# A change to a kernel

A Trainium2 kernel in raw Bass. Each change is traced through the code before it is run; then its result is given, and at the end why.

## The inputs

From the reference program:

~~~python
kernel_name = 'mk_conv_seq_d2_conv_nhwc256_r2_77eefb'
~~~

The reference program's inputs, by name, type and shape:

~~~text
x: float32 [2, 128, 128, 128]
L0_conv_n1_g: float32 [128]
L0_conv_n1_b: float32 [128]
L0_conv_n2_g: float32 [128]
L0_conv_n2_b: float32 [128]
L0_conv_w1: float32 [2, 8, 16, 16]
L0_conv_b1: float32 [2, 8, 16]
L0_conv_w2: float32 [2, 8, 16, 16]
L0_conv_b2: float32 [2, 8, 16]
L0_conv_mw1: float32 [128, 512]
L0_conv_mb1: float32 [512]
L0_conv_mw2: float32 [512, 128]
L0_conv_mb2: float32 [128]
L1_conv_n1_g: float32 [128]
L1_conv_n1_b: float32 [128]
L1_conv_n2_g: float32 [128]
L1_conv_n2_b: float32 [128]
L1_conv_w1: float32 [2, 8, 16, 16]
L1_conv_b1: float32 [2, 8, 16]
L1_conv_w2: float32 [2, 8, 16, 16]
L1_conv_b2: float32 [2, 8, 16]
L1_conv_mw1: float32 [128, 512]
L1_conv_mb1: float32 [512]
L1_conv_mw2: float32 [512, 128]
L1_conv_mb2: float32 [128]
~~~

## The kernel

This version passes the check below. Parts that the changes do not touch are left out, as marked.

~~~python
from contextlib import ExitStack
import numpy as np
import concourse.bass as bass
from concourse import mybir
F32 = mybir.dt.float32
F32R = mybir.dt.float32r
I32 = mybir.dt.int32
ALU = mybir.AluOpType
ACT = mybir.ActivationFunctionType
P = 128
IMAGES, LAYERS = 2, 2
H = W = C = 128
HALF = C // 2
BLOCK = 16
BLOCKS = HALF // BLOCK
LATENT = 4 * C
CHUNKS = LATENT // P
KWS = W // 2
ROWS = 4
TILES = H // ROWS
TOK = ROWS * W
GROUP = 4
CGROUPS = C // GROUP
BATCHES = KWS // GROUP
UNITS = 2 * BATCHES + 2
LN_EPS = 1e-5
LAM = 0.01
DC = float(np.sqrt(H * W))
MAGIC = float(0x5F3759DF - 2 ** 22 - 2 ** 30)
STEPS = [(layer, image) for layer in range(LAYERS) for image in range(IMAGES)]
LAG = 2
PAIRS = TILES // 2
RS = PAIRS + LAG
BATCH = (2, 4, 4, 5, 5, 5, 5, 2)
PRO_POOL = (1, 2, 2, 2, 2, 2, 2, 0)
PRO_ACT = (1, 2, 2, 3, 3, 3, 2, 1)
CHAIN = 12
MASKS = 3 * BLOCKS
CONSTS = 7 * P + MASKS
EVEN = KWS + 1
PB = 8
R_DVE = 20
EARLY = 13
SOON = 24
V_DVE = SOON // 2 + 2
V_ACT = CGROUPS - V_DVE
R_POOL0 = TILES - R_DVE
ROW0_BATCH = 4
Z_DVE0 = TILES - sum(PRO_ACT) - sum(PRO_POOL)
SPEC_IN = 16 * 6
RAW_IN = MLP_IN = 16 * 2
X_CREDIT = 2
def row_of():
    h = np.arange(P)
    h[:HALF], h[HALF] = np.arange(1, HALF + 1), 0
    return h
# ... lines 57 to 59 left out
    turn = 2 * np.pi / P
# ... lines 61 to 80 left out
class Chain:
    def __init__(self, eng, sem):
        self.eng, self.sem, self.base, self.trip, self.n = eng, sem, 0, None, 0
    def add(self, ins):
        ins.then_inc(self.sem, 1)
        self.n += 1
    def settle(self):
        at = self.base + self.n
        self.eng.wait_ge(self.sem, at if self.trip is None else self.trip * self.per + at)
    def enter(self, trip, per, first):
        self.base, self.n, self.trip, self.per = self.base + self.n - first * per, 0, trip, per
    def leave(self, end):
        assert self.n == self.per, self.n
        self.base, self.n, self.trip = self.base + end * self.per, 0, None
def afno(nc, x, consts, params, out):
    ctx = ExitStack()
    with ctx:
        top = [(nc.sbuf_base + 63) // 64 * 64]
        def at(name, shape, offset, dtype=F32):
            return nc.alloc_sbuf_tensor_at(name, shape, dtype, offset=offset)
        def size(shape):
            return int(np.prod(shape[1:])) * 4
        def sb(name, shape, dtype=F32):
            offset = top[0]
            top[0] = (offset + size(shape) + 31) // 32 * 32
            return at(name, shape, offset, dtype)
        def sem(name):
            return ctx.enter_context(nc.semaphore(name))
# ... lines 109 to 120 left out
        def rows_of(s):
            return paired[s % 2]
        def spec_of(s):
            return spectra[(s + 1) % 2]
        def y_of(s):
            return columns_of[s % 2]
        def v_of(s):
            return paired[(s + 1) % 2]
        def resid_of(s):
            return arena[s % 2]
        cst = sb("cst", [P, CONSTS])
        FW, FH, IH, DE, DO, IDENT, REVERSE = (cst[:, i * P:(i + 1) * P] for i in range(7))
# ... lines 133 to 145 left out
        stats = sb("stats", [P, 2, 4 * ROWS, 3])
        rstd = sb("rstd", [P, 2, 4 * ROWS])
# ... lines 148 to 164 left out
        xnext = at("xnext", [P, 4, ROWS, C], o); o += size(xnext.shape)
        gz = at("gz", [P, 4, ROWS, C], o); o += size(gz.shape)
        hn = at("hn", [P, 2, ROWS, C], o); o += size(hn.shape)
        hth = at("hth", [P, 2, TOK], o, F32R); o += size(hth.shape)
        htl = at("htl", [P, 2, TOK], o, F32R); o += size(htl.shape)
        gel = at("gel", [P, 2, CHUNKS, TOK], o); o += size(gel.shape)
        mw1h = at("mw1h", [P, LATENT], o, F32R); o += size(mw1h.shape)
        mw1l = at("mw1l", [P, LATENT], o, F32R); o += size(mw1l.shape)
        mw2 = at("mw2", [P, CHUNKS, C], o); o += size(mw2.shape)
        mb2rep = at("mb2rep", [P, C], o); o += size(mb2rep.shape)
        shift = at("shift", [P, 2, 4 * ROWS], o); o += size(shift.shape)
        assert o <= work_end
        o = arena_at[1]
        pst = at("pst", [P, TILES * ROWS, 3], o); o += size(pst.shape)
        prs = at("prs", [P, TILES * ROWS], o); o += size(prs.shape)
        pnm = at("pnm", [P, TILES * ROWS], o); o += size(pnm.shape)
        pva = at("pva", [P, PB * ROWS], o); o += size(pva.shape)
        pn0 = at("pn0", [P, PB * ROWS], o); o += size(pn0.shape)
        ps = ctx.enter_context(nc.psum_tensor("ps", [P, 8, 512], F32))
        between = nc.dram_tensor("between", [IMAGES, H, W, C], F32).ap()
        aside = nc.dram_tensor("aside", [IMAGES, TILES, W, ROWS, C], F32).ap()
# ... lines 186 to 189 left out
        st_pro, z_dve, z_act, z_pool, gz_done, r_done, r_dve = (
            sem(n) for n in ("st_pro", "z_dve", "z_act", "z_pool", "gz_done", "r_done", "r_dve"))
# ... lines 192 to 196 left out
        ih_mm, v_act, v_dve = sem("ih_mm"), sem("v_act"), sem("v_dve")
        mlp_w, mlp_b_mm, mlp_b = sem("mlp_w"), sem("mlp_b_mm"), sem("mlp_b")
        iw_mm, h2_done, rs_done = sem("iw_mm"), sem("h2_done"), sem("rs_done")
        iw_soon = sem("iw_soon")
        hn_done, t_mm, hi_out, lo_out = sem("hn_done"), sem("t_mm"), sem("hi_out"), sem("lo_out")
        f1_mm, gelu_out, f2_mm, x_out, mb2_done, z_new = (
            sem("f1_mm"), sem("gelu_out"), sem("f2_mm"), sem("x_out"), sem("mb2_done"), sem("z_new"))
        xn_in = [sem(f"xn_in{i}") for i in range(4)]
        x_st = [sem(f"x_st{i}") for i in range(2)]
        row0_in, row0_st = sem("row0_in"), sem("row0_st")
        early_st, late_st = sem("early_st"), sem("late_st")
        gz_st = [sem(f"gz_st{i}") for i in range(4)]
        resid_in = [sem(f"resid_in{i}") for i in range(3)]
        dve_own, pool_own = sem("dve_own"), sem("pool_own")
        source = [x[0], x[1], between[0], between[1]]
        target = [between[0], between[1], out[0], out[1]]
        def tile_of(j, r):
            t = 2 * j + r // 2
            return t * -1 + (TILES - 1) if r % 2 else t
        def rows(dram, h0, n):
            return dram[bass.ds(h0, n), :, :].rearrange("h w c -> w h c")
        def transfers(sp, dram, tile, j, r, done, row0, store):
            last = isinstance(j, int) and 4 * j + r == TILES - 1
            h0 = tile_of(j, r) * ROWS + (1 if r % 2 == 0 or last else 0)
            whole = [(rows(dram, h0, ROWS - last), tile[:, 1:] if last else tile, done)]
            if last:
                whole.append((rows(dram, 0, 1), tile[:, 0:1], row0))
            for far, near, signal in whole:
                sp.dma_start(far if store else near, near if store else far).then_inc(signal, 16)
        block = ctx.enter_context(nc.Block())
        def inverse_std(dve, chain, m2, v, y, t):
            chain.add(dve.tensor_scalar(v, m2, -0.5 / C, -0.5 * LN_EPS, ALU.mult, ALU.add))
            chain.settle()
            chain.add(dve.tensor_scalar(y.bitcast(I32), v.bitcast(I32), -0.5, MAGIC, ALU.mult, ALU.add))
            for _ in range(3):
                chain.settle()
                chain.add(dve.tensor_tensor(t, y, y, ALU.mult))
                chain.settle()
                chain.add(dve.tensor_tensor(t, t, v, ALU.mult))
                chain.settle()
                chain.add(dve.scalar_tensor_tensor(y, t, 1.5, y, ALU.add, ALU.mult))
            chain.settle()
        def spectrum_of(n):
            return n if isinstance(n, int) and n < 2 else n - 2
        def place(c):
            return c % HALF, c // HALF
        def evict_a(copy, s, q, cg, r):
            dst = spec_of(s)[:, :, q, :, bass.ds(GROUP * cg, GROUP)]
            return copy(dst, ps[:, 2 + r].rearrange("p (i k r) -> p k r i", i=GROUP, r=2))
        def pairs(row):
            return row.rearrange("p (t e) -> p t e", e=2)
        def zrow(s, h):
            return rows_of(s)[:, :, bass.ds(h, 1), :].rearrange("p t h e -> p t (h e)")
        RESID_IN = (16 * 4, 16 * 4, 16 * (TILES - 8))
        def by_row(tile):
            return tile.rearrange("p h (t e) -> p h t e", e=2)
        def ztile(s, h0):
            return rows_of(s)[:, :, bass.ds(h0, ROWS), :].rearrange("p t h e -> p h t e")
        def gains(g):
            return pairs(g).unsqueeze(1).to_broadcast([P, ROWS, C // 2, 2])
        def evict_v(copy, s, cg, r):
            n = GROUP // 2
            return copy(v_of(s)[:, bass.ds(n * cg, n), :, :], ps[:, r].rearrange("p (t e h) -> p t h e", t=n, e=2))
        @block.sync
        def _(sp):
            def load_spectral(layer):
                p = params[layer]
                sp.dma_start(wraw[0:HALF], p["blocks"][0:HALF]).then_inc(spec_in, 16)
                for j in range(2):
                    sp.dma_start(wraw[HALF:, :, j], p["blocks"][HALF:, :, 1 - j]).then_inc(spec_in, 16)
                sp.dma_start(vectors[:, 0:3, :], p["vectors"]).then_inc(spec_in, 16)
                b2 = p["b2"].unsqueeze(0).to_broadcast([P, 2, 2, HALF])
                sp.dma_start(b2rep[:, :, :, :], b2).then_inc(spec_in, 16)
                sp.dma_start(betarow[0:1, :], p["n1_b"]).then_inc(spec_in, 16)
            def load_gain(layer):
                sp.dma_start(gain1[:, :], params[layer]["n1_g"].to_broadcast([P, C])).then_inc(gain_in, 16)
            def load_raw(layer):
                sp.dma_start(mw1raw[:, :], params[layer]["mw1"]).then_inc(raw_in, 16)
                sp.dma_start(columns[:, :], params[layer]["columns"]).then_inc(raw_in, 16)
            def load_mlp(layer):
                p = params[layer]
                sp.dma_start(mw2[:, :, :], p["mw2"].rearrange("(m k) c -> k m c", m=CHUNKS)).then_inc(mlp_in, 16)
                sp.dma_start(mb2rep[:, :], p["mb2"].to_broadcast([P, C])).then_inc(mlp_in, 16)
            def load_first(b, a, n, h):
                sp.dma_start(first[:, a:a + n, :], rows(source[0], h, n)).then_inc(x_in[b], 16)
            at_row = [ROWS * sum(BATCH[:b]) for b in range(len(BATCH) + 1)]
            for b in range(len(BATCH)):
                lo, hi = at_row[b], at_row[b + 1]
                if lo <= HALF < hi:
                    load_first(b, lo, HALF - lo, lo + 1)
                    sp.dma_start(first[:, HALF, :], source[0][0]).then_inc(row0_in, 16)
                    load_first(b, HALF + 1, hi - HALF - 1, HALF + 1)
                else:
                    load_first(b, lo, hi - lo, lo + (lo < HALF))
            def slot_of(t):
                return 2 * t if t < TILES // 2 else 2 * (TILES - 1 - t) + 1
            turns = sorted(range(TILES), key=lambda t: 2 * t + 1 if t < R_POOL0 else t - R_POOL0)
            for t in turns:
                if t < R_POOL0:
                    sp.wait_ge(r_done, t + 1)
                else:
                    sp.wait_ge(r_dve, t - R_POOL0 + 1)
                sp.dma_start(aside[0, slot_of(t)], first[:, ROWS * t:ROWS * t + ROWS, :]).then_inc(
                    early_st if t < EARLY else late_st, 16)
            def put_aside(s, j, r):
                sp.wait_ge(r_done, R_POOL0 + TILES * s + 4 * j + r + 1)
                to = aside[(s + 1) % 2, bass.ds(4 * j + r, 1)].rearrange("t w h c -> w (t h) c")
                sp.dma_start(to, gz[:, r]).then_inc(gz_st[r], 16)
            for s, (layer, _) in enumerate(STEPS):
                last = s == len(STEPS) - 1
                if s:
                    for i in range(2):
                        sp.wait_ge(x_st[i], 16 * (TILES // 2) * s)
                    sp.wait_ge(row0_st, 16 * s)
                    for r in range(4):
                        sp.wait_ge(gz_st[r], 16 * (TILES // 4) * s)
# ... lines 313 to 315 left out
                load_raw(layer)
                sp.wait_ge(y_done, (UNITS + 1) * (s + 1))
                load_mlp(layer)
                if not last and STEPS[s + 1][0] != layer:
                    load_gain(layer + 1)
                    load_spectral(layer + 1)
                def load(j, r):
                    sp.wait_ge(r_done, R_POOL0 + TILES * s + 4 * j + r - 3)
                    transfers(sp, source[s + 1], xnext[:, r], j, r, xn_in[r], row0_in, False)
                def store(j, r):
                    sp.wait_ge(x_out, X_CREDIT + TILES * s + 4 * j + r + 1)
                    transfers(sp, target[s], xout[:, r % 2], j, r, x_st[r % 2], row0_st, True)
                if not last:
                    for r in range(4):
                        load(0, r)
                for n in range(TILES):
                    sp.wait_ge(ih_mm, CGROUPS * s + n + 1)
                    sp.dma_start(resid_of(s)[:, ROWS * n:ROWS * n + ROWS, :], aside[s % 2, n]).then_inc(
                        resid_in[min(n // 4, 2)], 16)
                if not last:
                    with sp.Fori(1, TILES // 4 - 1) as j:
                        for r in range(4):
                            store(j - 1, r)
                            load(j, r)
                            put_aside(s, j - 1, r)
                    for r in range(4):
                        store(TILES // 4 - 2, r)
                        load(TILES // 4 - 1, r)
                        put_aside(s, TILES // 4 - 2, r)
                    for r in range(4):
                        store(TILES // 4 - 1, r)
                    for r in range(4):
                        put_aside(s, TILES // 4 - 1, r)
                else:
                    with sp.Fori(0, TILES // 4 - 1) as j:
                        for r in range(4):
                            store(j, r)
                    for r in range(4):
                        store(TILES // 4 - 1, r)
            for i in range(2):
                sp.wait_ge(x_st[i], 16 * (TILES // 2) * len(STEPS))
            sp.wait_ge(row0_st, 16 * len(STEPS))
        @block.tensor
        def _(pe):
            def dc_bias(n):
                pe.wait_ge(spec_built, n + 1)
                if n:
                    pe.wait_ge(h2_done, TILES * IMAGES * n)
                for q in range(2):
                    mm = pe.matmul(ps[:, 7, q:q + 1], w1s[0:HALF, 0, q].rearrange("p r c -> p (r c)"),
                                   beta64[0:HALF, q:q + 1], start=(q == 0), stop=True, skip_group_check=True)
                mm.then_inc(dc_mm, 1)
            def evicted(s, cg):
                if s == 0:
                    pe.wait_ge(a_act, cg + 1)
                elif cg % 2:
                    pe.wait_ge(a_dve, CGROUPS // 2 * (s - 1) + cg // 2 + 1)
                else:
                    pe.wait_ge(a_act, CGROUPS + CGROUPS // 2 * (s - 1) + cg // 2 + 1)
            def dft_w(s):
                if s:
                    pe.wait_ge(z_new, TILES * s)
                else:
                    pe.wait_ge(z_dve, Z_DVE0)
                    pe.wait_ge(z_act, sum(PRO_ACT))
                    pe.wait_ge(z_pool, sum(PRO_POOL))
                for cg in range(CGROUPS):
                    if cg >= 4:
                        evicted(s, cg - 4)
                    for i in range(GROUP):
                        mm = pe.matmul(ps[:, 2 + cg % 4, P * i:P * i + P], rows_of(s)[:, (GROUP * cg + i) // 2, :, i % 2], FW,
                                       start=True, stop=True)
                    mm.then_inc(s1_mm, 1)
            def dft_h(s, n):
                g, q = spectrum_of(n), n % 2
                b = g // 2
                if g >= 2:
                    pe.wait_ge(g_out, 2 * BATCHES * s + g - 1)
                for i in range(GROUP):
                    mm = pe.matmul(ps[:, q, P * i:P * i + P],
                                   spec_of(s)[:, GROUP * b + i, q].rearrange("p r c -> p (r c)"), FH,
                                   start=True, stop=True)
                mm.then_inc(s2_mm, 1)
# ... lines 399 to 405 left out
                def both(dst, src, w_even, w_odd, start):
                    pe.matmul(dst[:, :, 0:EVEN], w_even, src[:, :, 0:EVEN], start=start, stop=True,
                              skip_group_check=True)
                    return pe.matmul(dst[:, :, EVEN:], w_odd, src[:, :, EVEN:], start=False, stop=True,
                                     skip_group_check=True)
# ... lines 411 to 425 left out
            def mix2(s, n):
                q, kws = n % 2, 1 if n in (2, 3) else GROUP
                pe.wait_ge(o_out, UNITS * s + n + 1)
                if n >= 2:
                    pe.wait_ge(v_out, UNITS * s + n - 1)
                for i in range(kws):
                    mm = pe.matmul(ps[:, 4 + q, P * i:P * i + P], osb[:, q, i, :],
                                   w2s[:, q].rearrange("p r c -> p (r c)"), start=True, stop=True)
                mm.then_inc(m2_mm, 1)
# ... lines 435 to 452 left out
            def edges(s):
                pe.wait_ge(t_edge, s + 1)
                for i, m in enumerate((REVERSE, IDENT)):
                    mm = pe.matmul(ps[:, 6, 0:2 * C], m, tedge[:, i].rearrange("p k c -> p (k c)"),
                                   start=(i == 0), stop=(i == 1))
                mm.then_inc(x_mm, 1)
            def turned(s, cg):
                if cg > SOON + 3:
                    pe.wait_ge(v_act, V_ACT * s + cg // 2 + 1 + (cg - SOON - 3) // 2)
                elif cg % 2:
                    pe.wait_ge(v_dve, V_DVE * s + cg // 2 + 1)
                else:
                    pe.wait_ge(v_act, V_ACT * s + cg // 2 + 1)
            def first_pair(s, a, b):
                if a == 0:
                    pe.wait_ge(h2_done, TILES * s)
                for cg in (b - 2, b - 1):
                    turned(s, cg)
                t = slice(GROUP // 2 * a, GROUP // 2 * b)
                for bank, m, h0 in ((6, DE, 0), (7, DO, H - ROWS)):
                    dst = ps[:, bank - (2 if a else 0), 0:ROWS * GROUP * (b - a)]
                    mm = pe.matmul(dst, m, v_of(s)[:, t, h0:h0 + ROWS, :], start=True, stop=True)
                mm.then_inc(iw_soon if a == 0 else iw_mm, 1)
# ... lines 476 to 489 left out
            def mlp_bias(s):
                pe.wait_ge(raw_in, RAW_IN * (s + 1))
                for m in range(CHUNKS):
                    mm = pe.matmul(ps[:, 0, m:m + 1], mw1raw[:, P * m:P * m + P], beta2[:, 0:1],
                                   start=(m == 0), stop=(m == CHUNKS - 1), skip_group_check=True)
                mm.then_inc(mlp_b_mm, 1)
            def idft_w(s, p):
                pe.wait_ge(h2_done, TILES * s + 2 * p)
                even = v_of(s)[:, :, bass.ds(p * ROWS, ROWS), :]
                odd = v_of(s)[:, :, bass.ds(p * -ROWS + (H - ROWS), ROWS), :]
                pe.matmul(ps[:, 6], DE, even, start=True, stop=True)
                if isinstance(p, int) and p == PAIRS - 1:
                    dst = ps[:, 7].rearrange("p (t h e) -> p t h e", h=ROWS, e=2)
                    pe.matmul(dst[:, :, 1:], DO, odd[:, :, 1:], start=True, stop=True, skip_group_check=True)
                    mm = pe.matmul(dst[:, :, 0], DE, odd[:, :, 0], start=False, stop=True, skip_group_check=True)
                else:
                    mm = pe.matmul(ps[:, 7], DO, odd, start=True, stop=True)
                mm.then_inc(iw_mm, 1)
            def turn(s, n, r):
                pe.wait_ge(hn_done, TILES * s + n + 1)
                if not (isinstance(n, int) and n < 2):
                    pe.wait_ge(lo_out, TILES * s + n - 1)
                for i in range(ROWS):
                    mm = pe.transpose(ps[:, 4 + r % 2, P * i:P * i + P], hn[:, r % 2, i, :], IDENT)
                mm.then_inc(t_mm, 1)
            def fc1(s, n, r, m):
                if m == 0:
                    pe.wait_ge(lo_out, TILES * s + n + 1)
                if not (isinstance(n, int) and n == 0 and m < 2):
                    pe.wait_ge(gelu_out, CHUNKS * TILES * s + CHUNKS * n + m - 1)
                h, l = mw1h[:, P * m:P * m + P], mw1l[:, P * m:P * m + P]
                bank = ps[:, 2 + m % 2]
                pe.matmul(bank, h, hth[:, r % 2, :], start=True, stop=False)
                pe.matmul(bank, h, htl[:, r % 2, :], start=False, stop=False)
                pe.matmul(bank, l, hth[:, r % 2, :], start=False, stop=True).then_inc(f1_mm, 1)
            def fc2(s, n, r, m):
                pe.wait_ge(gelu_out, CHUNKS * TILES * s + CHUNKS * n + m + 1)
                if m == 0:
                    pe.wait_ge(x_out, X_CREDIT + TILES * s + n - 1)
                for i in range(ROWS):
                    mm = pe.matmul(ps[:, r % 2, P * i:P * i + P], gel[:, r % 2, m, P * i:P * i + P], mw2[:, m, :],
                                   start=(m == 0 and i == 0), stop=(m == CHUNKS - 1), skip_group_check=True)
                if m == CHUNKS - 1:
                    mm.then_inc(f2_mm, 1)
            def keep_warm(n):
                for _ in range(n):
                    pe.matmul(ps[:, 2, 0:P], IDENT, FH, start=True, stop=True)
            def mlp(s):
                turned(s, SOON + 3)
                first_pair(s, SOON, CGROUPS)
                mlp_bias(s)
                idft_w(s, 1)
                keep_warm(14)
                turn(s, 0, 0)
                keep_warm(5)
                pe.wait_ge(mlp_w, s + 1)
                for m in range(CHUNKS):
                    fc1(s, 0, 0, m)
                    if m == 1:
                        pe.wait_ge(mlp_b, s + 1)
                        turn(s, 1, 1)
                pe.wait_ge(mlp_in, MLP_IN * (s + 1))
                def tile(j, r):
                    n = 4 * j + r
                    known = n if isinstance(j, int) else 4
                    for m in range(CHUNKS):
                        if known + 1 < TILES:
                            fc1(s, n + 1, r + 1, m)
                        fc2(s, n, r, m)
                        if m == 0 and r % 2 == 0 and known + 4 < TILES:
                            idft_w(s, 2 * j + r // 2 + 2)
                        if m == 1 and known + 2 < TILES:
                            turn(s, n + 2, r + 2)
# ... lines 563 to 576 left out
        def _(act):
            def a_out(s, q, j, r):
                act.wait_ge(s1_mm, CGROUPS * s + CGROUPS // 2 * q + 4 * j + r + 1)
                evict_a(act.copy, s, q, 4 * j + r, r).then_inc(a_act, 1)
            def g_copy(s, n, q, first=False):
                act.wait_ge(s2_mm, 2 * BATCHES * s + spectrum_of(n) + 1)
                if first:
                    act.copy(nyq[HALF:P, q], ps[HALF:P, q, 0:P])
                else:
                    act.wait_ge(m1_mm, UNITS * s + n - 1)
                act.copy(gsb[:, q].rearrange("p j k -> p (j k)"), ps[:, q]).then_inc(g_out, 1)
            def e_copy(s, n, q, kws=GROUP):
                act.wait_ge(m1_mm, UNITS * s + n + 1)
                src = ps[:, 2 + q].rearrange("p (j k) -> p j k", j=GROUP)
                act.copy(usb[:, q, 0:kws, 0:EVEN], src[:, 0:kws, 0:EVEN]).then_inc(e_out, 1)
            def o_relu(s, n, q, kws=GROUP, first=False):
                act.wait_ge(u_out, UNITS * s + n + 1)
                if not first:
                    act.wait_ge(m2_mm, UNITS * s + n - 1)
                dst = osb[:, q, 0:kws, :].rearrange("p j k -> p (j k)")
                src = usb[:, q, 0:kws, :].rearrange("p j k -> p (j k)")
                act.activation(dst, src, ACT.Relu, bias=b1v[:, q:q + 1]).then_inc(o_out, 1)
            def v_out_(s, cg, r):
                act.wait_ge(ih_mm, CGROUPS * s + cg + 1)
                evict_v(act.copy, s, cg, r).then_inc(v_act, 1)
            def normal(s, j, r, part):
                n = 4 * j + r
                if part == 0:
                    act.wait_ge(rs_done, RS * s + 2 * j + r // 2 + 1)
                    if not (isinstance(j, int) and n < 2):
                        act.wait_ge(t_mm, TILES * s + n - 1)
# ... lines 608 to 612 left out
                if part:
                    ins.then_inc(hn_done, 1)
            def hi(s, n, r):
                act.wait_ge(t_mm, TILES * s + n + 1)
                act.copy(hth[:, r % 2, :], ps[:, 4 + r % 2]).then_inc(hi_out, 1)
            def gelu(s, n, r, m):
                act.wait_ge(f1_mm, CHUNKS * TILES * s + CHUNKS * n + m + 1)
                if m == 0 and not (isinstance(n, int) and n < 2):
                    act.wait_ge(f2_mm, TILES * s + n - 1)
                act.activation(gel[:, r % 2, m, :], ps[:, 2 + m % 2], ACT.Gelu, bias=mb1f[:, m:m + 1]).then_inc(
                    gelu_out, 1)
# ... lines 624 to 642 left out
            for s in range(len(STEPS)):
# ... lines 644 to 652 left out
                else:
                    act.wait_ge(r_done, R_POOL0)
                    act.wait_ge(r_dve, R_DVE)
                    act.wait_ge(early_st, 16 * EARLY)
# ... lines 657 to 661 left out
                for q in range(2):
                    e_copy(s, 2 + q, q, kws=1)
                    o_relu(s, 2 + q, q, kws=1)
                    if q == 0:
                        g_copy(s, 4, 0)
                def batch(b, last=False):
                    n = 2 * b + 2
                    g_copy(s, n + 1, 1)
                    e_copy(s, n, 0)
                    o_relu(s, n, 0)
                    if not last:
                        g_copy(s, n + 2, 0)
                    e_copy(s, n + 1, 1)
                    o_relu(s, n + 1, 1)
# ... lines 676 to 682 left out
                for cg in (SOON, SOON + 2, *range(SOON + 4, CGROUPS)):
                    v_out_(s, cg, cg % 4)
                for n in range(2):
                    for part in range(2):
                        normal(s, 0, n, part)
                    if n == 0:
                        hi(s, 0, 0)
                act.wait_ge(mlp_b, s + 1)
                for m in range(CHUNKS):
                    if m == 2:
                        hi(s, 1, 1)
                    gelu(s, 0, 0, m)
                def tile(j, r):
                    n = 4 * j + r
                    known = n if isinstance(j, int) else 4
                    for m in range(CHUNKS):
                        if m == 2 and known + 2 < TILES:
                            hi(s, n + 2, (r + 2) % 4)
                        if known + 1 < TILES:
                            gelu(s, n + 1, (r + 1) % 4, m)
                        if m == 0 and known + 2 < TILES:
                            normal(s, j + (r + 2) // 4, (r + 2) % 4, 1)
                        if m == 3 and known + 3 < TILES:
                            normal(s, j + (r + 3) // 4, (r + 3) % 4, 0)
# ... lines 707 to 715 left out
        def _(dve):
            own = Chain(dve, dve_own)
            def scale_spectral(n):
                dve.wait_ge(dc_mm, n + 1)
                own.add(dve.tensor_scalar(dcbias[:, :], ps[:, 7, 0:2], DC, None, ALU.mult))
                own.add(dve.tensor_scalar(betarow[0:1, :], betarow[0:1, :], DC, None, ALU.mult))
                for q in range(2):
                    for kind in range(2):
                        t = w1s[:, kind, q].rearrange("p r c -> p (r c)")
                        own.add(dve.tensor_scalar(t, t, gain64[:, q:q + 1], None, ALU.mult))
                own.settle()
                dve.nop().then_inc(spec_done, 1)
            def bn(buf, row, to):
                for i in range(ROWS - 2, -1, -2):
                    src = buf[:, bass.ds(row + i, 2), :].rearrange("p h c -> p c h")
                    ins = dve.bn_stats(to[:, i:i + 2, :].rearrange("p h k -> p (h k)"), src)
                return ins
# ... lines 733 to 751 left out
            for b in range(len(BATCH)):
                dve.wait_ge(x_in[b], 16 * (1 + (b == ROW0_BATCH)))
                if b == ROW0_BATCH:
                    dve.wait_ge(row0_in, 16)
                t0 = sum(BATCH[:b])
                for i in range(2 * BATCH[b]):
# ... lines 758 to 769 left out
            for b in range(len(BATCH)):
                t0 = sum(BATCH[:b])
                for t in range(t0 + PRO_POOL[b], t0 + BATCH[b] - PRO_ACT[b]):
                    for i in range(ROWS):
                        h = ROWS * t + i
                        ins = dve.tensor_scalar(zrow(0, h), pairs(first[:, h, :]), pst[:, h, 1:2], prs[:, h:h + 1],
                                                ALU.subtract, ALU.mult)
                    ins.then_inc(z_dve, 1)
            scale_spectral(0)
            def a_out(s, q, j, r):
                dve.wait_ge(s1_mm, CGROUPS * s + CGROUPS // 2 * q + 4 * j + r + 1)
                evict_a(dve.tensor_copy, s, q, 4 * j + r, r).then_inc(a_dve, 1)
            def residual(t):
                if t == R_POOL0:
                    dve.wait_ge(gain_in, 16)
                    own.add(dve.tensor_copy(ps[:, 7, C:2 * C], gain1[:, :]))
                    dve.wait_ge(z_dve, Z_DVE0)
                    dve.wait_ge(z_act, sum(PRO_ACT))
                    dve.wait_ge(z_pool, sum(PRO_POOL))
                    own.settle()
                else:
                    dve.wait_ge(r_dve, t - R_POOL0)
                h = slice(ROWS * t, ROWS * t + ROWS)
                tmp = ps[:, 6].rearrange("p (h c) -> p h c", h=ROWS)
                own.add(dve.tensor_tensor(by_row(tmp), ztile(0, ROWS * t), gains(ps[:, 7, C:2 * C]), ALU.mult))
                own.settle()
                dve.tensor_tensor(first[:, h, :], first[:, h, :], tmp, ALU.add).then_inc(r_dve, 1)
            def combine(s, n, q, kws=GROUP):
                dve.wait_ge(e_out, UNITS * s + n + 1)
                odd = ps[:, 2 + q].rearrange("p (j k) -> p j k", j=GROUP)[:, 0:kws, EVEN:]
                u = usb[:, q, 0:kws, :]
                ops = (ALU.add, ALU.subtract) if kws > 1 else (ALU.subtract, ALU.add)
                dve.tensor_tensor(u[:, :, EVEN:], u[:, :, 1:KWS], odd, ops[1])
                ins = dve.tensor_tensor(u[:, :, 1:KWS], u[:, :, 1:KWS], odd, ops[0])
                ins.then_inc(u_out, 1)
# ... lines 805 to 825 left out
            def edges(s):
                dve.wait_ge(y_done, (UNITS + 1) * s + 4)
                own.settle()
                shift = yedge[0:1, 0, 0].rearrange("p c q -> p q c")
                own.add(dve.tensor_tensor(shift, shift, betarow[0:1, :].rearrange("p (q c) -> p q c", q=2), ALU.add))
                own.settle()
                for i, op in enumerate((ALU.add, ALU.subtract)):
                    ins = dve.tensor_tensor(tedge[:, i], yedge[:, :, 0].rearrange("p k c q -> p k (c q)"),
                                            yedge[:, :, 1].rearrange("p k c q -> p k (c q)"), op)
                ins.then_inc(t_edge, 1)
            def edges_out(s):
                dve.wait_ge(x_mm, s + 1)
                dst = y_of(s)[:, :, :, 0:2].rearrange("p q c r -> p r q c")
                src = ps[:, 6, 0:2 * C].rearrange("p (r c q) -> p r q c", r=2, q=2)
                for r in range(2):
                    ins = dve.tensor_scalar(dst[:, r], src[:, r], 0.5, None, ALU.mult)
                ins.then_inc(y_done, 1)
            def v_out_(s, cg, r):
                dve.wait_ge(ih_mm, CGROUPS * s + cg + 1)
                evict_v(dve.tensor_copy, s, cg, r).then_inc(v_dve, 1)
            def split_weights(s):
                dve.wait_ge(raw_in, RAW_IN * (s + 1))
                own.add(dve.tensor_scalar(mw1h[:, :], mw1raw[:, :], gain2[:, 0:1], None, ALU.mult))
                own.settle()
                dve.scalar_tensor_tensor(mw1l[:, :], mw1raw[:, :], gain2[:, 0:1], mw1h[:, :].bitcast(F32),
                                         ALU.mult, ALU.subtract).then_inc(mlp_w, 1)
            def shift_bias(s):
                dve.wait_ge(mlp_b_mm, s + 1)
                dve.tensor_tensor(mb1f[:, :], ps[:, 0, 0:CHUNKS], mb1[:, :], ALU.add).then_inc(mlp_b, 1)
            def first_sums(s, a, b):
                t = slice(GROUP // 2 * a, GROUP // 2 * b)
                top, low = (by_row(resid_of(s)[:, ROWS * e:ROWS * e + ROWS, :])[:, :, t] for e in range(2))
                even, odd = (ps[:, bank - (2 if a else 0), 0:ROWS * GROUP * (b - a)].rearrange(
                    "p (t h e) -> p h t e", h=ROWS, e=2) for bank in (6, 7))
                return top, low, even, odd
            def h2_evens(s, a, b):
                top, low, even, _ = first_sums(s, a, b)
                own.add(dve.tensor_tensor(top, even, top, ALU.add))
                own.add(dve.tensor_tensor(low, even[:, ::-1], low, ALU.add))
            def h2_odds(s, a, b):
                top, low, _, odd = first_sums(s, a, b)
                own.add(dve.tensor_tensor(top, odd[:, ::-1], top, ALU.add))
                own.add(dve.tensor_tensor(low, low, odd, ALU.subtract))
            def h2(s, i, h):
                dve.wait_ge(iw_mm, PAIRS * s + 2 * i + h + 1)
                last = isinstance(i, int) and 2 * i + h == PAIRS - 1
                top, low = (by_row(resid_of(s)[:, bass.ds(ROWS * (4 * i + 2 * h + e), ROWS), :]) for e in range(2))
# ... lines 873 to 886 left out
                ins.then_inc(h2_done, 2)
            def lower(s, n, r):
                dve.wait_ge(hi_out, TILES * s + n + 1)
                dve.tensor_tensor(htl[:, r % 2, :], ps[:, 4 + r % 2], hth[:, r % 2, :].bitcast(F32),
                                  ALU.subtract).then_inc(lo_out, 1)
            def x_new(s, i, r):
                n = 4 * i + r
                known = n if isinstance(i, int) else 4
                dve.wait_ge(f2_mm, TILES * s + n + 1)
                dve.wait_ge(mb2_done, TILES * s + n + 1)
                if not (s == 0 and known < 2):
                    dve.wait_ge(x_st[r % 2], 16 * (TILES // 2 * s) + (n - r % 2) * 8)
                if s and known == 1:
                    dve.wait_ge(row0_st, 16 * s)
                t = resid_of(s)[:, bass.ds(ROWS * n, ROWS), :].rearrange("p h c -> p (h c)")
                dve.tensor_tensor(xout[:, r % 2].rearrange("p h c -> p (h c)"), ps[:, r % 2], t, ALU.add).then_inc(
                    x_out, 1)
            def last_tile(s):
                dve.wait_ge(f2_mm, TILES * (s + 1))
                dve.wait_ge(mb2_done, TILES * (s + 1))
                dve.wait_ge(x_st[1], 16 * (TILES // 2 * (s + 1) - 1))
                t = resid_of(s)[:, ROWS * (TILES - 1):, :].rearrange("p h c -> p (h c)")
                dve.tensor_tensor(xout[:, 1].rearrange("p h c -> p (h c)"), ps[:, 1], t, ALU.add).then_inc(x_out, 1)
            for s in range(len(STEPS)):
# ... lines 911 to 932 left out
                edges(s)
                def batch(b, last=False):
                    for q in range(2):
                        if not (last and q):
                            combine(s, 2 * b + 3 + q, 1 - q)
                        shrink(s, 2 * b + 2 + q, b, q)
# ... lines 939 to 953 left out
                h2_evens(s, 0, SOON)
                v_out_(s, SOON + 3, 3)
                own.settle()
                h2_odds(s, 0, SOON)
                own.settle()
                def pair(i, h):
                    q = 2 * i + h
                    known = q if isinstance(i, int) else 4
                    main = known < PAIRS
                    nxt = not last and known >= LAG
                    if main:
                        if known >= 2:
                            dve.wait_ge(hn_done, TILES * s + 2 * q - 2)
                        if known:
                            h2(s, i, h)
                        else:
                            dve.wait_ge(iw_mm, PAIRS * s + 1)
                            h2_evens(s, SOON, CGROUPS)
                            own.settle()
# ... lines 973 to 975 left out
                    if 1 <= known <= PAIRS:
                        lower(s, 2 * q - 2, (2 * h - 2) % 4)
                    if 3 <= known <= PAIRS or last and known > PAIRS:
                        x_new(s, i + (2 * h - 5) // 4, (2 * h - 5) % 4)
                    if main:
                        dve.wait_ge(h2_done, TILES * s + 2 * q + 2)
                        for e in range(2):
                            ins = bn(resid_of(s), (4 * i + 2 * h + e) * ROWS, stats[:, h, e * ROWS:(e + 1) * ROWS, :])
                    if nxt and known >= 4:
                        dve.wait_ge(z_new, TILES * s + 2 * q - 6)
                    if nxt:
                        for e in range(2):
                            dve.wait_ge(xn_in[2 * h + e], 16 * (TILES // 4 * s + i))
                            if isinstance(i, int) and 2 * (q - LAG) + e == TILES - 1:
                                dve.wait_ge(row0_in, 16 * (s + 2))
                            rows_ = slice((2 + e) * ROWS, (3 + e) * ROWS)
                            ins = bn(xnext[:, 2 * h + e], 0, stats[:, h, rows_, :])
                    if main or nxt:
                        own.add(ins)
                        own.settle()
                        a, b = 0 if main else 2 * ROWS, 4 * ROWS if nxt else 2 * ROWS
                        inverse_std(dve, own, stats[:, h, a:b, 2], var[:, a:b], rstd[:, h, a:b], nt0[:, a:b])
                        dve.scalar_tensor_tensor(shift[:, h, a:b], stats[:, h, a:b, 1], -1.0, rstd[:, h, a:b],
                                                 ALU.mult, ALU.mult).then_inc(rs_done, 1)
                    if 1 <= known <= PAIRS:
                        lower(s, 2 * q - 1, (2 * h - 1) % 4)
                    if known > PAIRS and not last:
                        x_new(s, i + (2 * h - 5) // 4, (2 * h - 5) % 4)
                    if known >= 2:
                        x_new(s, i + (2 * h - 4) // 4, 2 * h)
                pair(0, 0)
                shift_bias(s)
                pair(0, 1)
                dve.wait_ge(resid_in[1], RESID_IN[1] * (s + 1))
# ... lines 1010 to 1021 left out
        def _(pool):
            own = Chain(pool, pool_own)
            def build_spectral(n):
                pool.wait_ge(spec_in, SPEC_IN * (n + 1))
                if n:
                    pool.wait_ge(y_done, (UNITS + 1) * IMAGES * n)
                for dst, raw, cols in ((w1s[:, 0], wraw[:, 0], ((0, 1), (1, 0))), (w1s[:, 1], wraw[:, 0], ((1, 0), (0, 2))),
                                       (w2s[:, :], wraw[:, 1], ((0, 1), (1, 0)))):
# ... lines 1030 to 1035 left out
                own.settle()
                pool.nop().then_inc(spec_built, 1)
            def scale(s, h0, tmp):
                pool.tensor_tensor(by_row(tmp), ztile(s, h0), gains(gain1[:, :]), ALU.mult).then_inc(gz_done, 1)
            def residual(to, xtile, tmp):
                pool.tensor_tensor(to, xtile, tmp, ALU.add).then_inc(r_done, 1)
            pool.wait_ge(mask_in, 16)
            build_spectral(0)
            for b in range(len(BATCH)):
                pool.wait_ge(st_pro, b + 1)
                for t in range(sum(BATCH[:b]), sum(BATCH[:b]) + PRO_POOL[b]):
                    for i in range(ROWS):
# ... lines 1048 to 1050 left out
                    ins.then_inc(z_pool, 1)
            pool.wait_ge(gain_in, 16)
            pool.wait_ge(z_pool, sum(PRO_POOL))
            pool.wait_ge(z_act, sum(PRO_ACT))
            pool.wait_ge(z_dve, Z_DVE0)
            for t in range(R_POOL0):
                if t >= 2:
                    pool.wait_ge(r_done, t - 1)
                h = slice(ROWS * t, ROWS * t + ROWS)
                scale(0, ROWS * t, xout[:, t % 2])
                pool.wait_ge(gz_done, t + 1)
                residual(first[:, h, :], first[:, h, :], xout[:, t % 2])
            for s in range(len(STEPS)):
                last = s == len(STEPS) - 1
                if not last and STEPS[s + 1][0] != STEPS[s][0]:
                    pool.wait_ge(gain_in, 16 * 2)
                    build_spectral(STEPS[s + 1][0])
                pool.wait_ge(mlp_in, MLP_IN * (s + 1))
                def z_rows(j, r):
                    h0 = ROWS * tile_of(j, r)
                    for k in range(ROWS):
                        row = (2 + r % 2) * ROWS + k
                        ins = pool.tensor_scalar(zrow(s + 1, h0 + k), pairs(xnext[:, r, k, :]), rstd[:, r // 2, row:row + 1],
                                                 shift[:, r // 2, row:row + 1], ALU.mult, ALU.add)
                    ins.then_inc(z_new, 1)
                def bias(s, j, r):
                    t = resid_of(s)[:, bass.ds(ROWS * (4 * j + r), ROWS), :]
                    b = mb2rep[:, :].unsqueeze(1).to_broadcast([P, ROWS, C])
                    pool.tensor_tensor(t, t, b, ALU.add).then_inc(mb2_done, 1)
                def ready(j, r):
                    pool.wait_ge(rs_done, RS * s + 2 * (j + 1) + r // 2 + 1)
                def scaled(j, r):
                    m = 4 * j + r
                    pool.wait_ge(z_new, TILES * s + m + 1)
                    if s or m >= 4:
                        pool.wait_ge(gz_st[r], 16 * (TILES // 4 * s + j))
                    scale(s + 1, ROWS * tile_of(j, r), gz[:, r])
                def added(j, r):
                    pool.wait_ge(gz_done, R_POOL0 + TILES * s + 4 * j + r + 1)
                    residual(gz[:, r], xnext[:, r], gz[:, r])
                def biased(n):
                    pool.wait_ge(hn_done, TILES * s + n + 1)
                    bias(s, n // 4, n % 4)
                for n in range(TILES):
                    j, r = n // 4 - 1, n % 4
                    if j >= 0 and not last:
                        ready(j, r)
                        z_rows(j, r)
                        scaled(j, r)
                    if n >= 2:
                        biased(n - 2)
                    if j >= 0 and not last:
                        added(j, r)
                j = TILES // 4 - 1
                if not last:
                    ready(j, 0)
                    z_rows(j, 0)
                    z_rows(j, 1)
                for n in (TILES - 2, TILES - 1):
                    biased(n)
                if not last:
                    ready(j, 2)
                    z_rows(j, 2)
                    z_rows(j, 3)
                    scaled(j, 0)
                    for r in range(4):
                        if r < 3:
                            scaled(j, r + 1)
                        added(j, r)
    return nc
_PARAMS = ["n1_g", "n1_b", "n2_g", "n2_b", "w1", "b1", "w2", "b2", "mw1", "mb1", "mw2", "mb2"]
def kernel(**inputs):
    import numpy as _np
# ... lines 1124 to 1128 left out
    def given(name, a):
        a = _np.ascontiguousarray(a)
        arrays[f"in_{name}_dram"] = a
        return nc.dram_tensor(f"in_{name}_dram", a.shape, _mybir.dt.from_np(a.dtype), kind="ExternalInput").ap()
    def laid_out(layer):
        p = {n: _np.asarray(inputs[f"L{layer}_conv_{n}"]) for n in _PARAMS}
        def twice(a):
            return _np.concatenate([a, a], 0)
        def by_row(w):
            return w.reshape(2, 2, HALF, BLOCK).transpose(2, 0, 1, 3)
# ... lines 1139 to 1153 left out
    out = nc.dram_tensor("out_0_dram", (IMAGES, H, W, C), _mybir.dt.float32, kind="ExternalOutput").ap()
# ... lines 1155 to 1158 left out
~~~

## The check

Each version is built for the chip and then run in the instruction-level simulator with its race detector on. The run must end, and the outputs must be finite and agree with the reference within bounds. A version can fail by a data race, a semaphore race, a deadlock, NaN or inf, wrong values, a read of memory that it has not written, or a refusal by the build. The simulator fills memory that was never written with NaN and refuses most reads of bytes that still belong to an earlier tile.

## Change 1, to the kernel above

~~~diff
--- before.py
+++ after.py
@@ -30,7 +30,8 @@
 STEPS = [(layer, image) for layer in range(LAYERS) for image in range(IMAGES)]
 LAG = 2
 PAIRS = TILES // 2
-RS = PAIRS + LAG
+RS = PAIRS + 1
+Z_POOL = TILES - 2
 BATCH = (2, 4, 4, 5, 5, 5, 5, 2)
 PRO_POOL = (1, 2, 2, 2, 2, 2, 2, 0)
 PRO_ACT = (1, 2, 2, 3, 3, 3, 2, 1)
@@ -172,6 +173,7 @@
         mw1l = at("mw1l", [P, LATENT], o, F32R); o += size(mw1l.shape)
         mw2 = at("mw2", [P, CHUNKS, C], o); o += size(mw2.shape)
         mb2rep = at("mb2rep", [P, C], o); o += size(mb2rep.shape)
+        xlast = at("xlast", [P, 2, ROWS, C], o); o += size(xlast.shape)
         shift = at("shift", [P, 2, 4 * ROWS], o); o += size(shift.shape)
         assert o <= work_end
         o = arena_at[1]
@@ -322,6 +324,9 @@
                 def load(j, r):
                     sp.wait_ge(r_done, R_POOL0 + TILES * s + 4 * j + r - 3)
                     transfers(sp, source[s + 1], xnext[:, r], j, r, xn_in[r], row0_in, False)
+                def load_last():
+                    for r in (2, 3):
+                        transfers(sp, source[s + 1], xlast[:, r - 2], TILES // 4 - 1, r, xn_in[r], row0_in, False)
                 def store(j, r):
                     sp.wait_ge(x_out, X_CREDIT + TILES * s + 4 * j + r + 1)
                     transfers(sp, target[s], xout[:, r % 2], j, r, x_st[r % 2], row0_st, True)
@@ -338,9 +343,11 @@
                             store(j - 1, r)
                             load(j, r)
                             put_aside(s, j - 1, r)
+                    load_last()
                     for r in range(4):
                         store(TILES // 4 - 2, r)
-                        load(TILES // 4 - 1, r)
+                        if r < 2:
+                            load(TILES // 4 - 1, r)
                         put_aside(s, TILES // 4 - 2, r)
                     for r in range(4):
                         store(TILES // 4 - 1, r)
@@ -374,7 +381,8 @@
                     pe.wait_ge(a_act, CGROUPS + CGROUPS // 2 * (s - 1) + cg // 2 + 1)
             def dft_w(s):
                 if s:
-                    pe.wait_ge(z_new, TILES * s)
+                    pe.wait_ge(z_new, Z_POOL * s)
+                    pe.wait_ge(z_dve, Z_DVE0 + 2 * s)
                 else:
                     pe.wait_ge(z_dve, Z_DVE0)
                     pe.wait_ge(z_act, sum(PRO_ACT))
@@ -545,9 +553,10 @@
                 pe.wait_ge(mlp_w, s + 1)
                 for m in range(CHUNKS):
                     fc1(s, 0, 0, m)
+                    if m == 0:
+                        turn(s, 1, 1)
                     if m == 1:
                         pe.wait_ge(mlp_b, s + 1)
-                        turn(s, 1, 1)
                 pe.wait_ge(mlp_in, MLP_IN * (s + 1))
                 def tile(j, r):
                     n = 4 * j + r
@@ -689,7 +698,7 @@
                         hi(s, 0, 0)
                 act.wait_ge(mlp_b, s + 1)
                 for m in range(CHUNKS):
-                    if m == 2:
+                    if m == 1:
                         hi(s, 1, 1)
                     gelu(s, 0, 0, m)
                 def tile(j, r):
@@ -960,7 +969,7 @@
                     q = 2 * i + h
                     known = q if isinstance(i, int) else 4
                     main = known < PAIRS
-                    nxt = not last and known >= LAG
+                    nxt = not last and LAG <= known <= PAIRS
                     if main:
                         if known >= 2:
                             dve.wait_ge(hn_done, TILES * s + 2 * q - 2)
@@ -982,22 +991,38 @@
                         for e in range(2):
                             ins = bn(resid_of(s), (4 * i + 2 * h + e) * ROWS, stats[:, h, e * ROWS:(e + 1) * ROWS, :])
                     if nxt and known >= 4:
-                        dve.wait_ge(z_new, TILES * s + 2 * q - 6)
+                        dve.wait_ge(z_new, Z_POOL * s + 2 * q - 6)
                     if nxt:
                         for e in range(2):
                             dve.wait_ge(xn_in[2 * h + e], 16 * (TILES // 4 * s + i))
-                            if isinstance(i, int) and 2 * (q - LAG) + e == TILES - 1:
-                                dve.wait_ge(row0_in, 16 * (s + 2))
                             rows_ = slice((2 + e) * ROWS, (3 + e) * ROWS)
                             ins = bn(xnext[:, 2 * h + e], 0, stats[:, h, rows_, :])
+                    if nxt and known == PAIRS:
+                        dve.wait_ge(hn_done, TILES * s + TILES - 2)
+                        dve.wait_ge(row0_in, 16 * (s + 2))
+                        for e in range(2):
+                            dve.wait_ge(xn_in[2 + e], 16 * (TILES // 4) * (s + 1))
+                            ins = bn(xlast[:, e], 0, stats[:, h, e * ROWS:(e + 1) * ROWS, :])
+                    if known == 1:
+                        lower(s, 1, 1)
                     if main or nxt:
                         own.add(ins)
                         own.settle()
-                        a, b = 0 if main else 2 * ROWS, 4 * ROWS if nxt else 2 * ROWS
+                        a, b = 0, 4 * ROWS if nxt else 2 * ROWS
                         inverse_std(dve, own, stats[:, h, a:b, 2], var[:, a:b], rstd[:, h, a:b], nt0[:, a:b])
                         dve.scalar_tensor_tensor(shift[:, h, a:b], stats[:, h, a:b, 1], -1.0, rstd[:, h, a:b],
                                                  ALU.mult, ALU.mult).then_inc(rs_done, 1)
-                    if 1 <= known <= PAIRS:
+                    if nxt and known == PAIRS:
+                        dve.wait_ge(rs_done, RS * (s + 1))
+                        for e in range(2):
+                            h0 = ROWS * tile_of(TILES // 4 - 1, 2 + e)
+                            for k in range(ROWS):
+                                row = e * ROWS + k
+                                ins = dve.tensor_scalar(zrow(s + 1, h0 + k), pairs(xlast[:, e, k, :]),
+                                                        rstd[:, h, row:row + 1], shift[:, h, row:row + 1],
+                                                        ALU.mult, ALU.add)
+                            ins.then_inc(z_dve, 1)
+                    if 1 < known <= PAIRS:
                         lower(s, 2 * q - 1, (2 * h - 1) % 4)
                     if known > PAIRS and not last:
                         x_new(s, i + (2 * h - 5) // 4, (2 * h - 5) % 4)
@@ -1081,13 +1106,17 @@
                     pool.wait_ge(rs_done, RS * s + 2 * (j + 1) + r // 2 + 1)
                 def scaled(j, r):
                     m = 4 * j + r
-                    pool.wait_ge(z_new, TILES * s + m + 1)
+                    if m < Z_POOL:
+                        pool.wait_ge(z_new, Z_POOL * s + m + 1)
+                    else:
+                        pool.wait_ge(z_dve, Z_DVE0 + 2 * s + m - Z_POOL + 1)
                     if s or m >= 4:
                         pool.wait_ge(gz_st[r], 16 * (TILES // 4 * s + j))
                     scale(s + 1, ROWS * tile_of(j, r), gz[:, r])
                 def added(j, r):
-                    pool.wait_ge(gz_done, R_POOL0 + TILES * s + 4 * j + r + 1)
-                    residual(gz[:, r], xnext[:, r], gz[:, r])
+                    m = 4 * j + r
+                    pool.wait_ge(gz_done, R_POOL0 + TILES * s + m + 1)
+                    residual(gz[:, r], xnext[:, r] if m < Z_POOL else xlast[:, r - 2], gz[:, r])
                 def biased(n):
                     pool.wait_ge(hn_done, TILES * s + n + 1)
                     bias(s, n // 4, n % 4)
@@ -1102,16 +1131,12 @@
                     if j >= 0 and not last:
                         added(j, r)
                 j = TILES // 4 - 1
+                for n in (TILES - 2, TILES - 1):
+                    biased(n)
                 if not last:
                     ready(j, 0)
                     z_rows(j, 0)
                     z_rows(j, 1)
-                for n in (TILES - 2, TILES - 1):
-                    biased(n)
-                if not last:
-                    ready(j, 2)
-                    z_rows(j, 2)
-                    z_rows(j, 3)
                     scaled(j, 0)
                     for r in range(4):
                         if r < 3:
~~~

### Trace

**1. The hunks, in order.**
- `RS` goes from 18 to 17 (`PAIRS` = 16, `LAG` = 2). `Z_POOL = TILES - 2` = 30 is new.
- A new SBUF tensor `xlast [P, 2, ROWS, C]` (2·4·128·4 = 4096 bytes per partition) sits before `shift`.
- SP: `load_last()` loads tiles 30 and 31 into `xlast`, signalling `xn_in[2]`, `xn_in[3]` and `row0_in`. It is issued right after the `Fori`, and the loads of (7,2) and (7,3) into `xnext` go.
- PE: `dft_w` waits on `z_new >= 30*s` and `z_dve >= Z_DVE0 + 2*s`. `turn(s, 1, 1)` moves to m == 0, ahead of the `mlp_b` wait.
- ACT: `hi(s, 1, 1)` moves from m == 2 to m == 1.
- DVE: `nxt` ends at q = 16. That pair also takes statistics of `xlast` in `stats[:, 0, 0:8]` and writes z of tiles 30 and 31. `lower(s, 1, 1)` moves earlier.
- Pool: waits are recounted, `added` reads `xlast` for m >= 30, `biased(30)` and `biased(31)` move forward, and z_rows(7,2) and z_rows(7,3) go.

**2. Space and overlay.** The area grows by 4096 bytes. The lines giving its start and `work_end` are left out, so the total cannot be formed. `load_last` follows `sp.wait_ge(y_done, (UNITS + 1) * (s + 1))`, the same wait that admits the other loads into the work area. The previous step's `xlast` readers are closed by `sp.wait_ge(gz_st[r], 16 * (TILES // 4) * s)`. Those stores follow `r_done` of `added(7, 2)` and `added(7, 3)`, and `added` waits for the DVE's z through `z_dve` and `gz_done`.

**3. Source of `load_last`.** For s = 0 it is `x[1]`. For s = 1 it is `between[0]`, stored in step 0. For s = 2 it is `between[1]`, stored in step 1. The `x_st` and `row0_st` waits at the head of each step cover the last two.
For (7,3), `tile_of` gives 31 − 15 = 16. `last` is true, so three rows from 65 go to `tile[:, 1:]` and row 0 goes to `tile[:, 0:1]`. The shapes match. `row0_in` stands at 16 after the prologue and rises once per step; the DVE waits for `16 * (s + 2)`. It closes.

**4. Counts of `z_new`, `z_dve`, `rs_done`.** The Pool loop covers j = 0..6 (28 tiles), then z_rows(7,0) and z_rows(7,1), which makes 30 per step. The DVE adds 2 `z_dve` per step. `rs_done` rises in pairs 0..16, 17 times. `ready(7, 0)` wants RS·s + 2·8 + 1 = RS·s + 17, which is met. In step 3 only 16 rises occur, but nothing later uses 17·4. These agree.

**5. Can pair 16 overwrite live statistics?** It writes `stats`, `rstd` and `shift` at h = 0. The lower half was last read by ACT for tiles 28 and 29, closed by `dve.wait_ge(hn_done, TILES * s + TILES - 2)`. The upper half was read by Pool for tiles 24 and 25, closed by `z_new >= 30*s + 26`. The DVE reads its own `rstd` and `shift` after `dve.wait_ge(rs_done, RS * (s + 1))`, so that read waits for the producer's semaphore.

**6. Can the DVE's z writes hit rows PE still reads?** `rows_of(s+1)` is `v_of(s)`. Rows 60..67 are read by `idft_w(s, 15)`. The DVE passed `iw_mm >= 16*s + 16` in pair 15's `h2`, before pair 16. Pool then scales tiles 30 and 31 only after its `z_dve` waits. This is ordered.

**7. Does the earlier `turn(s,1,1)` form a cycle?** PE fc1(0, m=0) needs `lo_out` 1, then `turn(1)` needs `hn_done` 2. ACT's four `normal` calls need only the first `rs_done`. ACT then passes `mlp_b`, given by `shift_bias` before `pair(0, 1)`. It runs gelu m=0 (needs `f1_mm` 1) and then `hi(1)` (needs `t_mm` 2). The DVE's `lower(s, 0)` precedes `lower(s, 1, 1)`. No cycle appears. Bank 5, written by `turn(1)`, was read by the first pair's h2 before the rs_done that leads to `hn_done`.

**8. Do two loads on one `xn_in` now overlap?** `load(j, r)` waits for `r_done >= R_POOL0 + 32*s + 4*j + r - 3`, meaning tile 4j+r−4 has been added. Adding it needed its z, its statistics, and so the DVE's wait on that `xn_in[r]` for trip j−1. Under that rule one `xn_in[r]` has one load outstanding. `load_last` has no such wait.
The last `Fori(1, 7)` trip is j = 6. For r = 3 SP does:
- `store(5, 3)`: waits for `x_out` of tile 23;
- `load(6, 3)`: waits for `r_done` of tile 23, then starts a DMA that adds 16 to `xn_in[3]`;
- `put_aside(5, 3)`: waits for `r_done` of tile 23 again.

Then `load_last` starts a DMA on `xn_in[2]` and one on `xn_in[3]`. Neither `put_aside(5, 3)` nor anything else between waits for `load(6, 3)` to land.

**9. Which DVE wait consumes it?** Tile 27 is (6,3). In pair i = 7, h = 1 (q = 15) the DVE runs `dve.wait_ge(xn_in[2 * h + e], 16 * (TILES // 4 * s + i))`. In step 0 that is `xn_in[3] >= 112`. Six earlier loads gave 96 and `load(6, 3)` should give the last 16, but `load_last` may give any part of it, up to all 16.
Could SP's progress imply that this wait has passed? `x_new(23)` is the 2q−5 call of q = 14, one pair earlier. Tile 23 is added after z from pair q = 13. So neither orders `load_last` after the wait in pair 15. The same holds for `xn_in[2]` and tile 26: `store(5, 3)` also needs only pair 14.

**10. Does sharing one SP queue order the two?** The Trainium skill's DMA page says completion is not FIFO per issuing engine. It also says that two DMAs in flight sharing a semaphore can satisfy a wait early, through the later one's increments. Both loads use `xn_in[3]` and have different sizes and destinations, and nothing between them waits for the first to land. Thus the value 112 can be reached by different increments, and `bn(xnext[:, 3], ...)` could read tile 27 before it has landed. The total-count wait `16 * 8 * (s+1)` in pair 16 is sound; the one at 112 is not. The passing code splits `resid_in` three ways and `early_st` from `late_st`, which keeps partial counts off a shared semaphore.

**11. Weighing.** Counts, cycles, buffer reuse and sources close. The left-out parts of `pair` could hide little here, since the orders in steps 8 and 9 are printed. The space total stays open. The fault is on every schedule in structure: unordered increments of `xn_in[3]` around a partial-count wait, first in step 0 at pair 15. A stale read of `xnext` would be its consequence, so the expected first report is the semaphore race.

Verdict before the run: it fails with a semaphore race (chance of passing: 9 in 100).

### Result

The version failed with a semaphore race.

~~~text
SemaphoreRace: DVE (I-11084) waits for semaphore $161 xn_in3 >= 112, which can be met by SP (I-414) (incremented it to 112) and also by SP (I-428) (incremented it to 128): on hardware the wait may pass after either.
~~~

## Trying a fix

Steps 8 to 10 found it: DVE's `xn_in3 >= 112` wait is met by `load(6, 3)` (I-414, to 112) or `load_last` (I-428, to 128). A separate `xl_in` leaves seven loads per step on `xn_in[2]` and `xn_in[3]`.

~~~diff
--- before.py
+++ after.py
@@ -205,4 +205,5 @@
             sem("f1_mm"), sem("gelu_out"), sem("f2_mm"), sem("x_out"), sem("mb2_done"), sem("z_new"))
         xn_in = [sem(f"xn_in{i}") for i in range(4)]
+        xl_in = sem("xl_in")
         x_st = [sem(f"x_st{i}") for i in range(2)]
         row0_in, row0_st = sem("row0_in"), sem("row0_st")
@@ -327,5 +328,5 @@
                 def load_last():
                     for r in (2, 3):
-                        transfers(sp, source[s + 1], xlast[:, r - 2], TILES // 4 - 1, r, xn_in[r], row0_in, False)
+                        transfers(sp, source[s + 1], xlast[:, r - 2], TILES // 4 - 1, r, xl_in, row0_in, False)
                 def store(j, r):
                     sp.wait_ge(x_out, X_CREDIT + TILES * s + 4 * j + r + 1)
@@ -995,5 +996,5 @@
                     if nxt:
                         for e in range(2):
-                            dve.wait_ge(xn_in[2 * h + e], 16 * (TILES // 4 * s + i))
+                            dve.wait_ge(xn_in[2 * h + e], 16 * ((TILES // 4 - h) * s + i))
                             rows_ = slice((2 + e) * ROWS, (3 + e) * ROWS)
                             ins = bn(xnext[:, 2 * h + e], 0, stats[:, h, rows_, :])
@@ -1001,6 +1002,6 @@
                         dve.wait_ge(hn_done, TILES * s + TILES - 2)
                         dve.wait_ge(row0_in, 16 * (s + 2))
+                        dve.wait_ge(xl_in, 16 * 2 * (s + 1))
                         for e in range(2):
-                            dve.wait_ge(xn_in[2 + e], 16 * (TILES // 4) * (s + 1))
                             ins = bn(xlast[:, e], 0, stats[:, h, e * ROWS:(e + 1) * ROWS, :])
                     if known == 1:
~~~

Each `xn_in` again has one load outstanding. DVE waits for both `xl_in` loads together, 32 per step, and the next step's loads follow `gz_st`. With h = 1 the old count of 8 per step becomes 7, so steps 1 and 2 meet their waits. The remaining risks are one more semaphore and a hidden race over the work area that `xlast` shares, whose overlay lines are left out. Those weigh moderately. Chance of passing: 77 in 100.

The patched version passed the check.

The run confirms that `xl_in` and the seven-load count close the race, with no second fault behind it; it was not run on a chip. The patch cures the fault and adds no wait before `load_last`, so the early prefetch stays. It gives up only separate signals for tiles 30 and 31: statistics of tile 30 now wait for tile 31 too. `xn_in[2]` is changed by the same lines, though no run tested it alone.

## Why change 1 failed

For a wait for at least a count, an uncounted increment is safe when it is ordered after the wait or after the increments that the wait counted. `load_last` was ordered after neither. In the passing kernel `load(7, 3)` first needed `r_done` of tile 27, which follows that tile's statistics and so the wait.

A chip could be harmed too: the Trainium skill's DMA page reports stale reads when two DMAs in flight share a semaphore.

The trace in hindsight. Steps 8 to 10 decided it, and they hold apart from one detail. Step 9 says that `load_last` may give "any part of it, up to all 16". Both transfers have 128 partitions outermost and go through SP's row, so both use all 16 engines. By the Trainium skill's DMA page, the later semaphore write on each engine lands after the earlier one. When the count first reaches 112, `load_last` can therefore have given at most 8 of the 16. The other engines may still be writing tile 27, so the race stands.

The space doubt of step 2 is settled, since the build went through with `xlast`.

To carry over. When a prefetch loses its credit wait because it gets its own buffer, check whether its completion semaphore still has a consumer waiting for a partial count. A new buffer removes the memory hazard but not the shared count.
